# A change to a kernel

A Trainium2 kernel in raw Bass. Each change is traced through the code before it is run; then its result is given, and at the end why.

## The inputs

From the reference program:

~~~python
kernel_name = 'mk_adaln_d2_jaxref_r8_0af8b9'
~~~

The reference program's inputs, by name, type and shape:

~~~text
L0_attn_x: float32 [4, 1024, 128]
L0_attn_qkv_w: float32 [128, 384]
L0_attn_qkv_b: float32 [384]
L0_attn_out_w: float32 [128, 128]
L0_attn_out_b: float32 [128]
L0_attn_proj: float32 [16, 8, 64]
L0_ffn_Wr: float32 [128, 64]
L0_ffn_br: float32 [64]
L0_ffn_Wup: float32 [64, 128, 32]
L0_ffn_bup: float32 [64, 32]
L0_ffn_Wgate: float32 [64, 128, 32]
L0_ffn_bgate: float32 [64, 32]
L0_ffn_Wdown: float32 [64, 32, 128]
L0_ffn_bdown: float32 [64, 128]
L0_c: float32 [4, 128]
L0_wmod: float32 [128, 768]
L1_attn_W_qkv: float32 [384, 128]
L1_attn_W_out: float32 [128, 128]
L1_attn_b_out: float32 [128]
L1_ffn_w_gate: float32 [352, 128]
L1_ffn_w_up: float32 [352, 128]
L1_ffn_w_down: float32 [128, 352]
L1_c: float32 [4, 128]
L1_wmod: float32 [128, 768]
~~~

## The kernel

This version passes the check below. Parts that the changes do not touch are left out, as marked.

~~~python
from contextlib import ExitStack
import concourse.bass as bass
from concourse import mybir
F32 = mybir.dt.float32
F16 = mybir.dt.float16
BF16 = mybir.dt.bfloat16
U32 = mybir.dt.uint32
ALU = mybir.AluOpType
ACT = mybir.ActivationFunctionType
AX = mybir.AxisListType
ds = bass.ds
P = 128
NB = 4
L = 1024
T = NB * L
ST = 512
NC = L // P
WS = 64.0
NH, HD, MF = 16, 8, 64
E, HH = 64, 32
GS, NG = 64, T // 64
BUDGET = NG * 16
EBLK = E * HH // P
FS = 32768.0
LN_EPS = 1e-5
FIRST = 1
# ... lines 27 to 30 left out
    def __init__(self, eng, sem, turn=None, per=0, first=0):
        self.eng, self.sem, self.turn, self.per, self.n, self.first = eng, sem, turn, per, 0, first
# ... lines 33 to 39 left out
def split_mm(nc, out, w_hi, w_lo, x_hi, x_lo, start=True, stop=True):
    nc.tensor.matmul(out, w_hi, x_hi, start=start, stop=False)
    nc.tensor.matmul(out, w_lo, x_hi, start=False, stop=False)
    return nc.tensor.matmul(out, w_hi, x_lo, start=False, stop=stop)
# ... lines 44 to 49 left out
    step(nc.vector.tensor_reduce(sc, blocks(src), AX.X, ALU.max, apply_absolute_value=True))
# ... lines 51 to 64 left out
def program(nc, x, qkv_w, qkv_b, out_w, out_b, proj, Wr, br, Wup, bup, Wgate, bgate, Wdown, bdown,
            c0, wmod0, W_qkv1, W_out1, b_out1, w_gate, w_up, w_down, c1, wmod1, out):
    hidden = nc.dram_tensor("hidden", (P, T // ST, EBLK, ST), F32, kind="Internal").ap()
# ... lines 68 to 70 left out
    with ctx:
# ... lines 72 to 86 left out
            def sem(name):
                taken.append(stage.enter_context(nc.semaphore(name)))
                return taken[-1]
            stage.callback(clear)
            return sem, stand
        banks = ctx.enter_context(nc.psum_tensor("bank", [P, 8, ST], F32))
        bank = [banks[:, i, :] for i in range(8)]
        XT = sb("XT", [P, T])
        Hhi, Hlo = sb("Hhi", [P, T], F16), sb("Hlo", [P, T], F16)
# ... lines 96 to 111 left out
        RS = sb("RS", [P, T // 2])
        keys = sb("keys", [P, T // 2])
        F2 = sb("F2", [P, T], F16)
        Wu = [sb(f"Wu{j}", [P, E * HH], F16) for j in "hl"]
        Wg = [sb(f"Wg{j}", [P, E * HH], F16) for j in "hl"]
        Wd = sb("Wd", [P, EBLK, P])
        bu, bg = sb("bu", [P, EBLK]), sb("bg", [P, EBLK])
        bd = [sb(f"bd{j}", [P, P], F16) for j in "hl"]
        spread = sb("spread", [P, EBLK, P], F16)
        ones16 = sb("ones16", [P, P], F16)
# ... lines 122 to 125 left out
        def layer_norm_steps(tag, tmp, sem, l, j0, h32=None):
            NJ = 4
            def tb(name, dt=F32):
                return [tmp.enter_context(nc.sbuf_tensor(f"{tag}_{name}{j}", [P, ST], dt)) for j in range(NJ)]
# ... lines 130 to 201 left out
        with ExitStack() as tmp:
            sem, _ = scoped(tmp)
            ln_sem, ln_stand = scoped(tmp)
            def tb(name, shape, dt=F32):
                return tmp.enter_context(nc.sbuf_tensor(name, shape, dt))
# ... lines 207 to 392 left out
        SORTED_RUN = L // 2
# ... lines 394 to 422 left out
        class Router:
            def __init__(self, tag, tmp, sem):
                def tb(name, shape):
                    return tmp.enter_context(nc.sbuf_tensor(f"{tag}_{name}", shape, F32))
# ... lines 427 to 440 left out
            def variance(self, pe, ps, u):
                pe.wait_ge(*self.done(u, "sq"))
                nc.tensor.matmul(ps, mean_w[:], self.sq[:], start=True, stop=True).then_inc(self.s["var"], 1)
            def logits(self, pe, ps, s, u):
                pe.wait_ge(*self.done(u, "lo"))
                for k in range(4):
                    tk = slice(s * ST + k * P, s * ST + k * P + P)
                    m = split_mm(nc, ps[:, k * E:(k + 1) * E], Hhi[:, tk], Hlo[:, tk], Wrs[0][:], Wrs[1][:])
                m.then_inc(self.s["r"], 1)
            def scores_back(self, pe, ps, u):
                pe.wait_ge(*self.done(u, "pr"))
                for k in range(2):
                    t = nc.tensor.transpose(ps[:, k * P:(k + 1) * P],
                                            self.pr[:, 2 * k:2 * k + 2, :].rearrange("p c e -> p (c e)"), ident[:])
                t.then_inc(self.s["t"], 1)
# ... lines 456 to 460 left out
            def inverse_root(self, act, ps, u):
                if u > 0:
                    act.wait_ge(*self.done(u - 1, "xn"))
                act.wait_ge(*self.done(u, "var"))
                nc.scalar.activation(self.rs[:], ps, ACT.Ln, bias=eps_ln[:]).then_inc(self.s["ln"], 1)
                act.wait_ge(*self.done(u, "ln"))
                nc.scalar.activation(self.rs[:], self.rs[:], ACT.Exp, scale=-0.5).then_inc(self.s["rs"], 1)
# ... lines 468 to 492 left out
                nc.vector.tensor_tensor(Hlo[:, own], self.hf[:], Hhi[:, own], ALU.subtract).then_inc(self.s["lo"], 1)
            def less_maximum(self, dve, ps, u):
                step = Chain(dve, self.s["dve"], u, 4, FIRST)
                lg = self.pr
                if u > 0:
                    dve.wait_ge(*self.done(u - 1, "t"))
                dve.wait_ge(*self.done(u, "r"))
                step(nc.vector.scalar_tensor_tensor(
                    lg[:], ps[:, 0:4 * E].rearrange("p (c e) -> p c e", e=E), 1.0 / WS,
                    brb[:].unsqueeze(1).to_broadcast([P, 4, E]), ALU.mult, ALU.add))
                step(nc.vector.tensor_reduce(self.mx[:], lg[:], AX.X, ALU.max))
                nc.vector.tensor_tensor(lg[:], lg[:], self.mx[:].unsqueeze(2).to_broadcast([P, 4, E]),
                                        ALU.subtract).then_inc(self.s["lg"], 1)
# ... lines 506 to 513 left out
            def take_scores(self, dve, ps, s, u):
                dve.wait_ge(*self.done(u, "t"))
                nc.vector.tensor_copy(RS[:, s * 256:(s + 1) * 256], ps[:, 0:256]).then_inc(self.s["td"], 1)
        def causal_attention():
            NCH, NU = T // P, T // ST
            with ExitStack() as tmp:
                sem, stand = scoped(tmp)
                def tb(name, shape):
                    return tmp.enter_context(nc.sbuf_tensor("att_" + name, shape, F32))
# ... lines 523 to 540 left out
                rt = Router("att_rt", tmp, sem)
# ... lines 542 to 554 left out
                with nc.Block() as block:
# ... lines 556 to 561 left out
                    def _(pe):
                        def project(s):
                            cols = slice(s * ST, (s + 1) * ST)
# ... lines 565 to 614 left out
                        def state(t):
                            pe.wait_ge(*keys_out(t + 1))
                            pe.wait_ge(s_["vd"], FIRST + t // 4 + 1)
                            for h in range(NH):
                                half, p = h % 2, h // 2
# ... lines 620 to 653 left out
                        def chunk(t):
# ... lines 655 to 668 left out
                            if ph == 3:
                                if s + 1 < NU:
                                    pe.wait_ge(s_["vd"], FIRST + s + 2)
                                if s > 0:
                                    pe.wait_ge(*rt.logits_taken(s - 1))
# ... lines 674 to 720 left out
                    def _(act):
                        def projected(s):
                            if s > 1:
                                act.wait_ge(s_["kt"], FIRST + 2 * (4 * s - 4))
                            for i, dst in enumerate((q, k)):
                                act.wait_ge(s_["qk"], FIRST + 2 * s + i + 1)
                                nc.scalar.activation(dst[s % 2][:], psX[i], ACT.Identity, bias=bqk[:, i:i + 1],
                                                     scale=1.0 / WS).then_inc(s_["qke"], 1)
# ... lines 729 to 754 left out
                        def gated(s):
                            act.wait_ge(s_["Y"], FIRST + s + 1)
                            act.wait_ge(s_["xu"], FIRST + s)
                            nc.scalar.activation(yt[:], psM, ACT.Identity, bias=ga_bo[:, 0, s // 2:s // 2 + 1],
                                                 scale=mod[:, 0, 2, s // 2:s // 2 + 1]).then_inc(s_["yd"], 1)
# ... lines 760 to 795 left out
                    def _(dve):
                        def values(s):
# ... lines 798 to 802 left out
                            nc.vector.scalar_tensor_tensor(
                                v1[:, s % 2, :, :, 0:HD], psM.rearrange("p (c h e) -> p c h e", h=NH, e=HD), 1.0 / WS,
                                bv[:].rearrange("p (h e) -> p h e", e=HD).unsqueeze(1).to_broadcast([P, 4, NH, HD]),
                                ALU.mult, ALU.add).then_inc(s_["vd"], 1)
# ... lines 807 to 813 left out
                        def state(t):
                            dve.wait_ge(s_["S"], states(t) + 1)
                            dve.wait_ge(*chunks_out(t))
                            if t % NC == 0:
                                ins = nc.vector.tensor_copy(Ss[t % 2][:], psM[:, 256:ST])
                            else:
                                dve.wait_ge(s_["Sv"], states(t))
                                ins = nc.vector.tensor_tensor(Ss[t % 2][:], Ss[(t - 1) % 2][:], psM[:, 256:ST], ALU.add)
                            ins.then_inc(s_["Sv"], 1)
                        def divide(t):
# ... lines 824 to 826 left out
                            nc.vector.tensor_scalar(den[:], res[:, :, HD], 1e-6, None, ALU.add).then_inc(s_["den"], 1)
# ... lines 828 to 833 left out
                        def add_x(s):
                            cols = slice(s * ST, (s + 1) * ST)
                            dve.wait_ge(s_["yd"], FIRST + s + 1)
                            nc.vector.tensor_tensor(XT[:, cols], XT[:, cols], yt[:], ALU.add).then_inc(s_["xu"], 1)
# ... lines 838 to 852 left out
                        def chunk(t):
# ... lines 854 to 874 left out
                            if ph == 2:
                                if s + 1 < NU:
                                    values(s + 1)
                                if s > 0:
                                    rt.less_maximum(dve, psM, s - 1)
                            if ph == 3 and s > 0:
                                rt.take_scores(dve, psX[0], s - 1, s - 1)
                        values(0)
                        for t in range(NCH):
                            chunk(t)
                        divide(NCH - 1)
                        add_x(NU - 1)
        def route():
            ITEMS = T // ST * EBLK
            SHIFTS = (27, 23, 19, 15, 11, 7, 3, 0)
# ... lines 890 to 914 stand in the diff
                same_half = tb("same_half", [P, P], F16)
# ... lines 916 to 946 stand in the diff
                        a, z = slice(0, E), slice(E, P)
                        step(nc.gpsimd.memset(first_half[a, z], 1.0))
                        for h, o in ((a, z), (z, a)):
                            step(nc.gpsimd.memset(same_half[h, h], 1.0))
                            step(nc.gpsimd.memset(below[h, h], 1.0))
                            step(nc.gpsimd.affine_select(out=below[h, h], in_=below[h, h], compare_op=ALU.is_gt,
                                                         fill=0.0, base=0, pattern=[[1, E]], channel_multiplier=-1))
                            step(nc.gpsimd.memset(swap[h, o], 1.0))
                            step(nc.gpsimd.affine_select(out=swap[h, o], in_=swap[h, o], compare_op=ALU.is_equal,
                                                         fill=0.0, base=0, pattern=[[-1, E]], channel_multiplier=1))
                            step(nc.gpsimd.memset(same_e[h, :], 1.0))
                            step(nc.gpsimd.affine_select(out=same_e[h, :], in_=same_e[h, :], compare_op=ALU.is_equal,
# ... lines 959 to 1035 stand in the diff
                        for r in range(ROUNDS):
                            pe.wait_ge(s_cnt, FIRST + r + 1)
                            nc.tensor.matmul(bank[0][:, 0:16], ones16[:], cnt[:], start=True,
                                             stop=True).then_inc(s_tot, 1)
                            n = (r + 1) * IN_ROUNDS // ROUNDS - r * IN_ROUNDS // ROUNDS
# ... lines 1041 to 1078 stand in the diff
                            dve.wait_ge(s_pc, FIRST + N_MASKS)
                            nc.vector.tensor_scalar(bits[:, r, :], kk[:], float(1 << shift), None, ALU.mult)
                        for i in range(len(SORT_LOCAL)):
                            sort_local(dve, last, s_sort, FIRST, pads, (rt.done(0, "td"),), i, i + 1)
                            products(1)
                        dve.wait_ge(s_sort, FIRST + len(SORT_LOCAL))
                        cur, at = key[0], 0
                        def exchange(size, flip, cols=slice(0, W)):
                            nonlocal cur, at
                            at = 1 - at
                            step(compare_exchange(key[at][:, cols], cur[:, cols], size, flip))
                            cur = key[at]
                        for size, flip in MERGE:
                            exchange(size, flip, slice(2 * SORTED_RUN, W))
                            products(2)
                        assert at == 0
                        exchange(W, True)
                        products(2)
                        for size, _ in MERGE:
                            exchange(size, False)
                            if size > 2:
                                products(2)
                        assert at == 1
                        nc.vector.drain().then_inc(s_top, 1)
                        products(BY_DVE - made_n)
                        dve.wait_ge(s_sw, FIRST + 32)
                        nc.vector.tensor_tensor(key[0][0:E, :], key[1][0:E, :], other[0:E, ::-1], ALU.max)
                        step(nc.vector.tensor_tensor(key[0][E:P, :], key[1][E:P, :], other[E:P, ::-1], ALU.min))
                        cur, at = key[0], 0
                        m = W
                        while m > GS:
# ... lines 1110 to 1171 stand in the diff
                sem, stand = scoped(tmp)
                def tb(name, n, shape=[P, ST]):
                    return [tmp.enter_context(nc.sbuf_tensor(f"ex_{name}{j}", shape, F32)) for j in range(n)]
                pg, hh = tb("pg", 4, [P, 2, ST]), tb("hh", 4)
                rec, y = tb("rec", 2), tb("y", 1)[0]
                sq, rs, xn, hf = (tb(n, 1)[0] for n in ("sq", "rs", "xn", "hf"))
                psW, psY, psD = bank[0:4], bank[4:6], bank[6]
                psC, psV = bank[7], bank[6]
                s_W, s_hh, s_dn = ([sem(f"ex_{n}{j}") for j in range(4)] for n in ("W", "hh", "dn"))
                s_pg = [sem(f"ex_pg{i}") for i in range(4)]
                s_D, s_dd, s_rec, s_y, s_x = (sem("ex_" + n) for n in ("D", "dd", "rec", "y", "x"))
                s_cen, s_sq, s_var, s_ln, s_rs, s_xn, s_h, s_hi, s_lo = (
                    sem("ex_" + n) for n in ("cen", "sq", "var", "ln", "rs", "xn", "h", "hi", "lo"))
                def upto(eng, s, n):
                    if not isinstance(n, int) or n > 0:
                        eng.wait_ge(s, FIRST + n)
# ... lines 1188 to 1194 left out
                with nc.Block() as block:
                    @block.sync
                    def _(sp):
# ... lines 1198 to 1200 left out
                        def buffer_used(t, i):
                            for k in (2 * i, 2 * i + 1):
                                sp.wait_ge(s_hh[k % 4], FIRST + t * 4 + k // 4 + 1)
# ... lines 1204 to 1216 left out
                    def _(pe):
# ... lines 1218 to 1222 left out
                        def variance(t):
                            upto(pe, s_sq, t + 1)
                            nc.tensor.matmul(psV[:, :], mean_w[:], sq[:], start=True, stop=True).then_inc(s_var, 1)
                        def tile(t, j, b, before):
                            cols = ds(t * ST, ST)
                            for k in range(EBLK + AHEAD):
# ... lines 1229 to 1241 left out
                                if k >= AHEAD:
                                    n = k - AHEAD
                                    upto(pe, s_hh[n % 4], t * 4 + n // 4 + 1)
                                    nc.tensor.matmul(psY[j][:, :], Wd[:, n, :], hh[n % 4][:], start=False,
                                                     stop=n == EBLK - 1).then_inc(s_dn[n % 4], 1)
# ... lines 1247 to 1255 left out
                    def _(act):
                        def normal(t, b):
# ... lines 1258 to 1260 left out
                            nc.scalar.activation(rs[:], psV[:, :], ACT.Ln, bias=eps_ln[:]).then_inc(s_ln, 1)
                            upto(act, s_ln, t + 1)
                            nc.scalar.activation(rs[:], rs[:], ACT.Exp, scale=-0.5).then_inc(s_rs, 1)
                            upto(act, s_xn, t + 1)
                            act.nop(nofuse=True)
                            nc.scalar.activation(Hhi[:, ds(t * ST, ST)], xn[:], ACT.Identity,
                                                 bias=mod[:, 1, 0, ds(b, 1)],
                                                 scale=mod[:, 1, 1, ds(b, 1)]).then_inc(s_hi, 1)
# ... lines 1269 to 1275 left out
                    def _(dve):
                        def normalise(t, b):
# ... lines 1278 to 1282 left out
                            nc.vector.tensor_scalar(hf[:], xn[:], mod[:, 1, 1, ds(b, 1)], mod[:, 1, 0, ds(b, 1)],
                                                    ALU.mult, ALU.add).then_inc(s_h, 1)
                        def h_low(t):
                            own = ds(t * ST, ST)
                            upto(dve, s_hi, t + 1)
                            upto(dve, s_h, t + 1)
                            nc.vector.tensor_tensor(Hlo[:, own], hf[:], Hhi[:, own], ALU.subtract).then_inc(s_lo, 1)
                        def tile(t, j, b, before):
                            cols = ds(t * ST, ST)
                            for k in range(EBLK):
# ... lines 1293 to 1303 left out
                                if k in (2, 4, 6, 8):
                                    part = slice((k // 2 - 1) * P, k // 2 * P)
                                    upto(dve, s_dd, t + 1)
                                    nc.vector.reciprocal(rec[1][:, part], rec[0][:, part]).then_inc(s_rec, 1)
# ... lines 1308 to 1315 left out
                            nc.vector.scalar_tensor_tensor(XT[:, cols], y[:], mod[:, 0, 5, ds(b, 1)],
                                                           XT[:, cols], ALU.mult, ALU.add).then_inc(s_x, 1)
# ... lines 1318 to 1320 left out
        def linear_attention():
            EPS = 1e-6
            NT, CH = T // ST, ST // P
            with ExitStack() as tmp:
                sem, stand = scoped(tmp)
                def tb(name, shape):
                    return tmp.enter_context(nc.sbuf_tensor("la_" + name, shape, F32))
# ... lines 1328 to 1332 left out
                at, atT, ot = ([tb(f"{n}{j}", [P, ST]) for j in range(2)] for n in ("at", "atT", "ot"))
# ... lines 1334 to 1336 left out
                s_nd, s_dn, s_rd, s_at, s_t, s_tc, s_o, s_ot, s_x = (
                    sem("la_" + n) for n in ("nd", "dn", "rd", "at", "t", "tc", "o", "ot", "x"))
                def upto(eng, s, n):
                    if n > 0:
                        eng.wait_ge(s, FIRST + n)
                stand()
                psQ, psKV, psA = bank[0:2], bank[2:6], bank[6]
                with nc.Block() as block:
# ... lines 1345 to 1349 left out
                    def _(pe):
                        pe.wait_ge(s_one, FIRST + 4)
                        with pe.Fori(0, NB) as b:
                            for c in range(NC + 2):
# ... lines 1354 to 1360 left out
                                if c in (1, 5):
                                    j = c // 4
                                    cols = ds(b * L + j * ST, ST)
                                    pe.wait_ge(s_qd[j], FIRST + b)
                                    split_mm(nc, psQ[j][:, :], W1[0][:, 0:P], W1[1][:, 0:P], Hhi[:, cols],
                                             Hlo[:, cols]).then_inc(s_q[j], 1)
# ... lines 1367 to 1400 left out
                with nc.Block() as block:
# ... lines 1402 to 1434 left out
                    def _(act):
                        for t in range(NT + 1):
# ... lines 1437 to 1440 left out
                            if t > 0:
# ... lines 1442 to 1444 left out
                                nc.scalar.activation(ot[n % 2][:], psO[n % 2][:, :], ACT.Identity,
                                                     bias=ga_bo[:, 1, b:b + 1],
                                                     scale=mod[:, 1, 2, b:b + 1]).then_inc(s_ot, 1)
                    @block.vector
                    def _(dve):
                        for t in range(NT + 2):
# ... lines 1451 to 1463 left out
                            if t > 1:
                                own = slice((t - 2) * ST, (t - 1) * ST)
                                upto(dve, s_ot, t - 1)
                                nc.vector.tensor_tensor(XT[:, own], XT[:, own], ot[t % 2][:], ALU.add).then_inc(s_x, 1)
        def fp4_network():
            CH = ST // P
            NT = T // ST
            with ExitStack() as tmp:
                sem, stand = scoped(tmp)
                def tb(name, shape, dt=F32):
                    return tmp.enter_context(nc.sbuf_tensor("ff_" + name, shape, dt))
# ... lines 1475 to 1483 left out
                psG, psU = (bank[2], bank[4]), (bank[3], bank[5])
# ... lines 1485 to 1499 left out
                with nc.Block() as block:
                    @block.tensor
                    def _(pe):
# ... lines 1503 to 1520 left out
                        def hidden_back(t):
                            upto(pe, s_hq, t + 1)
                            for k, n in enumerate(NBLK):
                                upto(pe, s_e3, t * 3 + k)
                                for c in range(CH):
                                    at = c * I_FF + k * P
# ... lines 1527 to 1711 left out
~~~

## The check

Each version is built for the chip and then run in the instruction-level simulator with its race detector on. The run must end, and the outputs must be finite and agree with the reference within bounds. A version can fail by a data race, a semaphore race, a deadlock, NaN or inf, wrong values, a read of memory that it has not written, or a refusal by the build. The simulator fills memory that was never written with NaN and refuses most reads of bytes that still belong to an earlier tile.

## Change 1, to the kernel above

~~~diff
--- before.py
+++ after.py
@@ -890,25 +890,27 @@
             ROUNDS = len(SHIFTS)
             AT_SWAP = len(SORT_LOCAL) + 2 * len(MERGE) + 2 * len(MERGE)
             BY_DVE = AT_SWAP + 10
-            IN_ROUNDS = 12
+            IN_ROUNDS, AHEAD = 12, 9
+            NU_, NGT, NM = 9, 6, 4
             W = T // 2
             with ExitStack() as tmp:
                 sem, stand = scoped(tmp)
                 def tb(name, shape, dt=F32):
                     return tmp.enter_context(nc.sbuf_tensor("so_" + name, shape, dt))
                 other = tb("other", [P, W])
-                G, gmin = tb("G", [P, 32]), tb("gmin", [P, 32])
+                gmin = tb("gmin", [P, 32])
                 kk, th = tb("kk", [P, 16]), tb("th", [P, 16])
-                lo = tb("lo", [P, 1])
                 bits = tb("bits", [P, 8, 16], U32)
                 cmp_, cnt = tb("cmp", [P, 16, 32], BF16), tb("cnt", [P, 16], F16)
                 ok = tb("ok", [P, 16])
                 key = [keys, tb("key1", [P, W])]
                 gt, eq, sel = tb("gt", [P, 32], F16), tb("eq", [P, 32], F16), tb("sel", [P, 32], F16)
-                K, h01, ne = tb("K", [P, 1]), tb("h01", [P, 1]), tb("ne", [P, 1])
-                cum, pre, gm = tb("cum", [P, 32]), tb("pre", [P, 32]), tb("gm", [P, 32])
+                h01, ne, lo_s, cum = tb("h01", [P, 1]), tb("ne", [P, 1]), tb("lo", [P, 1]), tb("cum", [P, 32])
                 zero32 = tb("zero32", [P, 32])
-                vh, vo, v = tb("vh", [P, 1]), tb("vo", [P, 1]), tb("v", [P, 1])
+                vv, v = tb("vv", [P, 2]), tb("v", [P, 1])
+                above_v = tb("above_v", [P, W])
+                scr = bank[7]
+                G, lo, pre, gm, chosen = (scr[:, 32 * i:32 * i + n] for i, n in enumerate((32, 1, 32, 32, 32)))
                 cg, cg16, need = tb("cg", [P, 1]), tb("cg16", [P, 1], F16), tb("need", [P, 1])
                 ends, nd = tb("ends", [P, 16], F16), tb("nd", [P, 16])
                 below = tb("below", [P, P], F16)
@@ -916,31 +918,34 @@
                 first_half = tb("first_half", [P, P], F16)
                 same_e = tb("same_e", [P, P], F16)
                 swap = tb("swap", [P, P], F16)
-                u = [tb(f"u{i}", [P, ST]) for i in range(4)]
-                g = [tb(f"g{q}", [P, ST]) for q in range(2)]
-                made = [tb(f"made{i}", [P, ST]) for i in range(4)]
-                psU, psG = bank[4:6], bank[6:8]
-                s_U, s_G, s_u, s_g, s_made = ([sem(f"so_{n}{q}") for q in range(2)] for n in ("U", "G", "u", "g", "made"))
-                s_store = [sem(f"so_store{i}") for i in range(4)]
+                u = [tb(f"u{i}", [P, ST]) for i in range(NU_)]
+                g = [tb(f"g{i}", [P, ST]) for i in range(NGT)]
+                made = [tb(f"made{i}", [P, ST]) for i in range(NM)]
+                psU, psG = bank[1:4], bank[4:7]
+                s_U, s_G, s_u, s_g, s_made = (sem(f"so_{n}") for n in ("U", "G", "u", "g", "made"))
+                s_store = [sem(f"so_store{i}") for i in range(NM)]
                 fhi, flo = tb("fhi", [P, W], F16), tb("flo", [P, W], F16)
                 s_pc, s_dve, s_top = sem("so_pc"), sem("so_dve"), sem("so_top")
                 s_sw, s_cnt, s_tot = sem("so_sw"), sem("so_cnt"), sem("so_tot")
                 s_eq, s_pe, s_sel, s_ne = (sem("so_" + n) for n in ("eq", "pe", "sel", "ne"))
-                s_vh, s_vo, s_cg, s_cgt, s_ends, s_ofs, s_f, s_f2 = (
-                    sem("so_" + n) for n in ("vh", "vo", "cg", "cgt", "ends", "ofs", "f", "f2"))
-                N_MASKS = 23
+                s_fl, s_fd, s_vh, s_vo, s_cg, s_cgt, s_ends, s_ofs, s_f, s_f2 = (
+                    sem("so_" + n) for n in ("fl", "fd", "vh", "vo", "cg", "cgt", "ends", "ofs", "f", "f2"))
+                N_MASKS = 22
                 last, LAST = NB - 1, T // ST - 1
                 rt = Router("so_rt", tmp, sem)
                 pads = [tb(f"pad{i}", [P, SORTED_RUN]) for i in range(2)]
                 s_sort = sem("so_sort")
-                def gates_copied(m):
-                    return max(0, m // 2 - (BY_DVE - m % 2 + 1) // 2)
+                def gate_taken(eng, m):
+                    if m >= BY_DVE:
+                        eng.wait_ge(s_g, FIRST + m - BY_DVE + 1)
+                    elif m >= 0:
+                        eng.wait_ge(s_made, FIRST + m + 1)
                 stand(dma=s_store)
                 with nc.allow_low_precision("counts up to 2048, exact in float16"), nc.Block() as block:
                     @block.gpsimd
                     def _(pool):
                         step = Chain(pool, s_pc, first=FIRST)
-                        for m in (below, same_half, first_half, same_e, swap, zero32, lo):
+                        for m in (below, same_half, first_half, same_e, swap, zero32):
                             step(nc.gpsimd.memset(m[:], 0.0))
                         step(nc.gpsimd.iota(kk[:], pattern=[[1, 16]], base=0, channel_multiplier=0,
                                             allow_small_or_imprecise_dtypes=True))
@@ -959,77 +964,79 @@
                                                          fill=0.0, base=0, pattern=[[0, 2], [-1, E]],
                                                          channel_multiplier=1))
                         assert step.n == N_MASKS
+                        pool.wait_ge(s_cnt, FIRST + 1)
                         for m in range(BY_DVE, ITEMS):
-                            q = m % 2
-                            pool.wait_ge(s_g[q], FIRST + gates_copied(m) + 1)
-                            pool.wait_ge(s_store[m % 4], 16 + 16 * (m // 4))
-                            nc.gpsimd.tensor_tensor(made[m % 4][:], u[m % 4][:], g[q][:],
-                                                    ALU.mult).then_inc(s_made[q], 1)
+                            pool.wait_ge(s_g, FIRST + m - BY_DVE + 1)
+                            pool.wait_ge(s_store[m % NM], 16 + 16 * (m // NM))
+                            nc.gpsimd.tensor_tensor(made[m % NM][:], u[m % NU_][:], g[(m - BY_DVE) % NGT][:],
+                                                    ALU.mult).then_inc(s_made, 1)
                     @block.scalar
                     def _(act):
                         rt.square(act, bank[0], 0)
-                        rt.inverse_root(act, bank[1], 0)
+                        rt.inverse_root(act, bank[7], 0)
                         rt.h_high(act, LAST, 0)
                         rt.exponent(act, 0)
                         for m in range(ITEMS):
-                            q, k = m % 2, m % EBLK
-                            act.wait_ge(s_U[q], FIRST + m // 2 + 1)
-                            if m > 3:
-                                act.wait_ge(s_made[q], FIRST + m // 2 - 1)
-                            nc.scalar.activation(u[m % 4][:], psU[q][:, :], ACT.Silu, bias=bu[:, k:k + 1],
-                                                 scale=1.0 / WS).then_inc(s_u[q], 1)
-                            if m >= BY_DVE:
-                                act.wait_ge(s_G[q], FIRST + m // 2 + 1)
-                                act.wait_ge(s_made[q], FIRST + m // 2)
-                                act.wait_ge(s_u[q], FIRST + m // 2 + 1)
-                                nc.scalar.activation(g[q][:], psG[q][:, :], ACT.Identity,
-                                                     bias=bg[:, k:k + 1]).then_inc(s_g[q], 1)
+                            k, n = m % EBLK, m - BY_DVE
+                            act.wait_ge(s_U, FIRST + m + 1)
+                            if m >= NU_:
+                                act.wait_ge(s_made, FIRST + m - NU_ + 1)
+                            nc.scalar.activation(u[m % NU_][:], psU[m % 3][:, :], ACT.Silu, bias=bu[:, k:k + 1],
+                                                 scale=1.0 / WS).then_inc(s_u, 1)
+                            if n >= 0:
+                                act.wait_ge(s_G, FIRST + m + 1)
+                                act.wait_ge(s_u, FIRST + m + 1)
+                                if n >= NGT:
+                                    act.wait_ge(s_made, FIRST + m - NGT + 1)
+                                nc.scalar.activation(g[n % NGT][:], psG[m % 3][:, :], ACT.Identity,
+                                                     bias=bg[:, k:k + 1]).then_inc(s_g, 1)
+                            if n == 24:
+                                act.wait_ge(s_vh, FIRST + 1)
+                                act.dma_start(vv[0:E, 1:2], vv[E:P, 0:1]).then_inc(s_vo, 16)
+                                act.dma_start(vv[E:P, 1:2], vv[0:E, 0:1]).then_inc(s_vo, 16)
+                        for i in range(2):
+                            cols = slice(i * W // 2, (i + 1) * W // 2)
+                            act.wait_ge(s_fd, FIRST + i + 1)
+                            nc.scalar.activation(fhi[:, cols], other[:, cols], ACT.Identity, scale=FS).then_inc(s_f, 1)
                     @block.sync
                     def _(sp):
                         def store(first, last):
                             for m in range(first, last):
-                                sp.wait_ge(s_made[m % 2], FIRST + m // 2 + 1)
-                                sp.dma_start(hidden[:, m // EBLK, m % EBLK, :], made[m % 4][:]).then_inc(s_store[m % 4], 16)
+                                sp.wait_ge(s_made, FIRST + m + 1)
+                                sp.dma_start(hidden[:, m // EBLK, m % EBLK, :], made[m % NM][:]).then_inc(s_store[m % NM], 16)
                         store(0, AT_SWAP)
                         sp.wait_ge(s_top, FIRST + 1)
                         sp.dma_start(other[0:E, :], key[1][E:P, :]).then_inc(s_sw, 16)
                         sp.dma_start(other[E:P, :], key[1][0:E, :]).then_inc(s_sw, 16)
-                        store(AT_SWAP, BY_DVE + IN_ROUNDS)
-                        sp.wait_ge(s_vh, FIRST + 1)
-                        sp.dma_start(vo[0:E, :], vh[E:P, :]).then_inc(s_vo, 16)
-                        sp.dma_start(vo[E:P, :], vh[0:E, :]).then_inc(s_vo, 16)
-                        store(BY_DVE + IN_ROUNDS, BY_DVE + IN_ROUNDS + 9)
-                        for part, src in ((0, fhi), (1, flo)):
-                            sp.wait_ge(s_f, FIRST + part + 1)
+                        store(AT_SWAP, ITEMS)
+                        for part, src, s in ((0, fhi, s_f), (1, flo, s_fl)):
+                            sp.wait_ge(s, FIRST + 2)
                             for half in range(2):
                                 dst = F2[E * part:E * part + E, :].rearrange("p (c a t) -> p c a t", a=2, t=P)
                                 sp.dma_start(dst[:, :, half, :], src[E * half:E * half + E, :].rearrange(
                                     "p (c t) -> p c t", t=P)).then_inc(s_f2, 16)
-                        store(BY_DVE + IN_ROUNDS + 9, ITEMS)
                         sp.wait_ge(s_f2, FIRST + 64)
-                        for i in range(4):
-                            sp.wait_ge(s_store[i], 16 + 16 * (T // ST * EBLK // 4))
+                        for i in range(NM):
+                            sp.wait_ge(s_store[i], 16 + 16 * (ITEMS // NM))
                     @block.tensor
                     def _(pe):
                         rt.centre(pe, bank[0], LAST, 0)
-                        rt.variance(pe, bank[1], 0)
+                        rt.variance(pe, bank[7], 0)
                         def up_and_gate(first, last):
                             for m in range(first, last):
-                                q, tile, k = m % 2, m // EBLK, m % EBLK
+                                tile, k = m // EBLK, m % EBLK
                                 cols, w = slice(tile * ST, tile * ST + ST), slice(k * P, k * P + P)
-                                pe.wait_ge(s_u[q], FIRST + m // 2)
-                                split_mm(nc, psU[q][:, :], Wu[0][:, w], Wu[1][:, w], Hhi[:, cols],
-                                         Hlo[:, cols]).then_inc(s_U[q], 1)
-                                if m - 2 < BY_DVE:
-                                    pe.wait_ge(s_made[q], FIRST + m // 2)
-                                else:
-                                    pe.wait_ge(s_g[q], FIRST + gates_copied(m))
-                                split_mm(nc, psG[q][:, :], Wg[0][:, w], Wg[1][:, w], Hhi[:, cols],
-                                         Hlo[:, cols]).then_inc(s_G[q], 1)
+                                if m > 2:
+                                    pe.wait_ge(s_u, FIRST + m - 2)
+                                split_mm(nc, psU[m % 3][:, :], Wu[0][:, w], Wu[1][:, w], Hhi[:, cols],
+                                         Hlo[:, cols]).then_inc(s_U, 1)
+                                gate_taken(pe, m - 3)
+                                split_mm(nc, psG[m % 3][:, :], Wg[0][:, w], Wg[1][:, w], Hhi[:, cols],
+                                         Hlo[:, cols]).then_inc(s_G, 1)
                         up_and_gate(0, 2)
-                        rt.logits(pe, bank[2], LAST, 0)
-                        rt.scores_back(pe, bank[3], 0)
-                        at = BY_DVE
+                        rt.logits(pe, bank[7], LAST, 0)
+                        rt.scores_back(pe, bank[0], 0)
+                        at = BY_DVE + AHEAD
                         up_and_gate(2, at)
                         pe.wait_ge(s_pc, FIRST + N_MASKS)
                         pe.wait_ge(*rt.done(0, "td"))
@@ -1041,38 +1048,38 @@
                             up_and_gate(at, at + n)
                             at += n
                         pe.wait_ge(s_eq, FIRST + 1)
-                        nc.tensor.matmul(bank[1][:, 0:32], ones16[:], gt[:], start=True, stop=True)
-                        nc.tensor.matmul(bank[1][:, 32:64], below[:], eq[:], start=True, stop=True)
-                        nc.tensor.matmul(bank[1][:, 64:96], same_half[:], eq[:], start=True, stop=True)
-                        nc.tensor.matmul(bank[1][:, 96:128], first_half[:], eq[:], start=True, stop=True).then_inc(s_pe, 1)
-                        up_and_gate(at, at + 2)
+                        nc.tensor.matmul(bank[0][:, 0:32], ones16[:], gt[:], start=True, stop=True)
+                        nc.tensor.matmul(bank[0][:, 32:64], first_half[:], eq[:], start=True, stop=True)
+                        nc.tensor.matmul(bank[0][:, 64:96], below[:], eq[:], start=True, stop=True)
+                        nc.tensor.matmul(bank[0][:, 96:128], same_half[:], eq[:], start=True, stop=True).then_inc(s_pe, 1)
+                        up_and_gate(at, at + 1)
                         pe.wait_ge(s_sel, FIRST + 1)
-                        nc.tensor.matmul(bank[2][:, 0:32], same_e[:], sel[:], start=True, stop=True).then_inc(s_ne, 1)
-                        up_and_gate(at + 2, at + 5)
+                        nc.tensor.matmul(bank[0][:, 128:160], same_e[:], sel[:], start=True, stop=True).then_inc(s_ne, 1)
+                        up_and_gate(at + 1, at + 4)
                         pe.wait_ge(s_cg, FIRST + 1)
-                        nc.tensor.matmul(bank[3][:, 0:1], same_e[:], cg16[:], start=True, stop=True).then_inc(s_cgt, 1)
-                        up_and_gate(at + 5, at + 7)
+                        nc.tensor.matmul(bank[0][:, 160:161], same_e[:], cg16[:], start=True, stop=True).then_inc(s_cgt, 1)
+                        up_and_gate(at + 4, at + 7)
                         pe.wait_ge(s_ends, FIRST + 1)
-                        nc.tensor.matmul(bank[0][:, 0:16], swap[:], ends[:], start=True, stop=True).then_inc(s_ofs, 1)
+                        nc.tensor.matmul(bank[0][:, 176:192], swap[:], ends[:], start=True, stop=True).then_inc(s_ofs, 1)
                         up_and_gate(at + 7, ITEMS)
                     @block.vector
                     def _(dve):
                         rt.take_centred(dve, bank[0], 0)
                         rt.normalise(dve, LAST, 0)
                         rt.h_low(dve, LAST, 0)
-                        rt.less_maximum(dve, bank[2], 0)
+                        rt.less_maximum(dve, bank[7], 0)
                         rt.divide_by_sum(dve, 0)
-                        rt.take_scores(dve, bank[3], LAST, 0)
+                        rt.take_scores(dve, bank[0], LAST, 0)
                         made_n = 0
                         def products(n):
                             nonlocal made_n
                             for m in range(made_n, made_n + n):
-                                q, k = m % 2, m % EBLK
-                                dve.wait_ge(s_G[q], FIRST + m // 2 + 1)
-                                dve.wait_ge(s_u[q], FIRST + m // 2 + 1)
-                                dve.wait_ge(s_store[m % 4], 16 + 16 * (m // 4))
-                                nc.vector.scalar_tensor_tensor(made[m % 4][:], psG[q][:, :], bg[:, k:k + 1],
-                                                               u[m % 4][:], ALU.add, ALU.mult).then_inc(s_made[q], 1)
+                                k = m % EBLK
+                                dve.wait_ge(s_G, FIRST + m + 1)
+                                dve.wait_ge(s_u, FIRST + m + 1)
+                                dve.wait_ge(s_store[m % NM], 16 + 16 * (m // NM))
+                                nc.vector.scalar_tensor_tensor(made[m % NM][:], psG[m % 3][:, :], bg[:, k:k + 1],
+                                                               u[m % NU_][:], ALU.add, ALU.mult).then_inc(s_made, 1)
                             made_n += n
                         step = Chain(dve, s_dve, first=FIRST)
                         for r, shift in enumerate(SHIFTS):
@@ -1110,62 +1117,67 @@
                             exchange(m, False)
                             m //= 2
                         groups = cur[:].rearrange("p (g k) -> p g k", k=GS)
-                        step(nc.vector.tensor_reduce(G[:], groups, AX.X, ALU.add))
+                        step(nc.vector.memset(lo, 0.0))
+                        step(nc.vector.tensor_reduce(G, groups, AX.X, ALU.add))
                         step(nc.vector.tensor_reduce(gmin[:], groups, AX.X, ALU.min))
                         dve.wait_ge(s_pc, FIRST + N_MASKS)
                         for r in range(ROUNDS):
-                            step(nc.vector.tensor_tensor(th[:].bitcast(U32), lo[:].bitcast(U32).to_broadcast([P, 16]),
+                            step(nc.vector.tensor_tensor(th[:].bitcast(U32), lo.bitcast(U32).to_broadcast([P, 16]),
                                                          bits[:, r, :], ALU.bitwise_or))
-                            step(nc.vector.tensor_tensor(cmp_[:], G[:].unsqueeze(1).to_broadcast([P, 16, 32]),
+                            step(nc.vector.tensor_tensor(cmp_[:], G.unsqueeze(1).to_broadcast([P, 16, 32]),
                                                          th[:].unsqueeze(2).to_broadcast([P, 16, 32]), ALU.is_ge))
                             nc.vector.tensor_reduce(cnt[:], cmp_[:], AX.X, ALU.add).then_inc(s_cnt, 1)
                             dve.wait_ge(s_tot, FIRST + r + 1)
                             step(nc.vector.scalar_tensor_tensor(ok[:], bank[0][:, 0:16], float(BUDGET), th[:],
                                                                 ALU.is_ge, ALU.mult))
-                            step(nc.vector.tensor_reduce(lo[:], ok[:], AX.X, ALU.max))
-                        step(nc.vector.tensor_scalar(gt[:], G[:], lo[:], None, ALU.is_gt))
-                        nc.vector.tensor_scalar(eq[:], G[:], lo[:], None, ALU.is_equal).then_inc(s_eq, 1)
+                            step(nc.vector.tensor_reduce(lo if r < ROUNDS - 1 else lo_s[:], ok[:], AX.X, ALU.max))
+                        nc.vector.tensor_scalar(gt[:], G, lo_s[:], None, ALU.is_gt)
+                        nc.vector.tensor_scalar(eq[:], G, lo_s[:], None, ALU.is_equal).then_inc(s_eq, 1)
                         dve.wait_ge(s_eq, FIRST + 1)
                         dve.wait_ge(s_pe, FIRST + 1)
-                        step(nc.vector.tensor_reduce(K[:], bank[1][:, 0:32], AX.X, ALU.add))
-                        step(nc.vector.tensor_scalar(K[:], K[:], -1.0, float(BUDGET), ALU.mult, ALU.add))
-                        step(nc.vector.tensor_reduce(h01[:], bank[1][:, 96:128], AX.X, ALU.add))
-                        step(nc.vector.tensor_tensor_scan(cum[:], bank[1][:, 64:96], zero32[:], 0.0, ALU.add, ALU.add))
-                        step(nc.vector.tensor_tensor(cum[:], cum[:], bank[1][:, 64:96], ALU.subtract))
-                        step(nc.vector.scalar_tensor_tensor(pre[:], bank[1][:, 32:64], h01[:], cum[:], ALU.add, ALU.add))
-                        step(nc.vector.scalar_tensor_tensor(pre[:], pre[:], K[:], eq[:], ALU.is_lt, ALU.mult))
-                        nc.vector.tensor_tensor(sel[:], pre[:], gt[:], ALU.add).then_inc(s_sel, 1)
-                        dve.wait_ge(s_sel, FIRST + 1)
-                        step(nc.vector.tensor_scalar(gm[:], sel[:], -2.0, 2.0, ALU.mult, ALU.add))
-                        step(nc.vector.tensor_tensor(gm[:], gm[:], gmin[:], ALU.max))
-                        nc.vector.tensor_reduce(vh[:], gm[:], AX.X, ALU.min).then_inc(s_vh, 1)
+                        step(nc.vector.tensor_reduce(h01[:], bank[0][:, 0:64], AX.X, ALU.add))
+                        step(nc.vector.tensor_tensor_scan(cum[:], bank[0][:, 96:128], zero32[:], 0.0, ALU.add, ALU.add))
+                        step(nc.vector.tensor_tensor(cum[:], cum[:], bank[0][:, 96:128], ALU.subtract))
+                        step(nc.vector.scalar_tensor_tensor(pre, bank[0][:, 64:96], h01[:], cum[:], ALU.add, ALU.add))
+                        step(nc.vector.scalar_tensor_tensor(pre, pre, float(BUDGET), eq[:], ALU.is_lt, ALU.mult))
+                        nc.vector.tensor_tensor(sel[:], pre, gt[:], ALU.add).then_inc(s_sel, 1)
+                        step(nc.vector.tensor_tensor(chosen, pre, gt[:], ALU.add))
+                        step(nc.vector.scalar_tensor_tensor(gm, chosen, 0.0, gmin[:], ALU.is_equal, ALU.max))
+                        nc.vector.tensor_reduce(vv[:, 0:1], gm, AX.X, ALU.min).then_inc(s_vh, 1)
                         dve.wait_ge(s_ne, FIRST + 1)
-                        step(nc.vector.tensor_reduce(ne[:], bank[2][:, 0:32], AX.X, ALU.add))
+                        step(nc.vector.tensor_reduce(ne[:], bank[0][:, 128:160], AX.X, ALU.add))
                         dve.wait_ge(s_vh, FIRST + 1)
                         dve.wait_ge(s_vo, FIRST + 32)
-                        step(nc.vector.tensor_tensor(v[:], vh[:], vo[:], ALU.min))
+                        step(nc.vector.tensor_reduce(v[:], vv[:], AX.X, ALU.min))
                         step(nc.vector.tensor_scalar(key[0][:], RS[:], v[:], None, ALU.is_gt, ALU.add, accum_out=cg[:]))
-                        nc.vector.tensor_copy(cg16[:], cg[:]).then_inc(s_cg, 1)
+                        nc.vector.tensor_reduce(cg16[:], cg[:], AX.X, ALU.max).then_inc(s_cg, 1)
                         step(nc.vector.tensor_scalar(key[1][:], RS[:], v[:], None, ALU.is_equal))
                         dve.wait_ge(s_cgt, FIRST + 1)
-                        step(nc.vector.scalar_tensor_tensor(need[:], ne[:], float(GS), bank[3][:, 0:1], ALU.mult,
+                        step(nc.vector.scalar_tensor_tensor(need[:], ne[:], float(GS), bank[0][:, 160:161], ALU.mult,
                                                             ALU.subtract))
                         step(nc.vector.tensor_tensor_scan(other[:], key[1][:], key[1][:], 0.0, ALU.add, ALU.max))
                         run = other[:].rearrange("p (c t) -> p c t", t=P)
-                        nc.vector.tensor_copy(ends[:], run[:, :, P - 1]).then_inc(s_ends, 1)
+                        nc.vector.tensor_reduce(ends[:], run[:, :, P - 1:P], AX.X, ALU.max).then_inc(s_ends, 1)
+                        nc.vector.scalar_tensor_tensor(above_v[:], RS[:], v[:], RS[:], ALU.is_gt, ALU.mult)
                         dve.wait_ge(s_ofs, FIRST + 1)
-                        step(nc.vector.tensor_copy(nd[E:P, :], bank[0][E:P, 0:16]))
-                        step(nc.vector.tensor_copy(nd[0:E, 1:16], bank[0][0:E, 0:15]))
-                        step(nc.vector.memset(nd[0:E, 0:1], 0.0))
-                        step(nc.vector.tensor_scalar(nd[:], nd[:], -1.0, need[:], ALU.mult, ALU.add))
-                        step(nc.vector.tensor_tensor(run, run, nd[:].unsqueeze(2).to_broadcast([P, 16, P]), ALU.is_le))
-                        step(nc.vector.tensor_tensor(other[:], other[:], key[1][:], ALU.mult))
-                        step(nc.vector.tensor_tensor(other[:], other[:], key[0][:], ALU.add))
-                        step(nc.vector.tensor_tensor(other[:], other[:], RS[:], ALU.mult))
-                        nc.vector.tensor_scalar(fhi[:], other[:], FS, None, ALU.mult).then_inc(s_f, 1)
-                        dve.wait_ge(s_f, FIRST + 1)
-                        nc.vector.scalar_tensor_tensor(flo[:], other[:], FS, fhi[:], ALU.mult,
-                                                       ALU.subtract).then_inc(s_f, 1)
+                        nc.vector.tensor_scalar(nd[E:P, :], bank[0][E:P, 176:192], -1.0, need[E:P, :], ALU.mult, ALU.add)
+                        nc.vector.tensor_scalar(nd[0:E, 1:16], bank[0][0:E, 176:191], -1.0, need[0:E, :], ALU.mult, ALU.add)
+                        step(nc.vector.tensor_scalar(nd[0:E, 0:1], need[0:E, :], 1.0, None, ALU.mult))
+                        for half in range(2):
+                            cols = slice(half * W // 2, (half + 1) * W // 2)
+                            for c in range(8 * half, 8 * half + 8):
+                                own = slice(c * P, (c + 1) * P)
+                                ins = nc.vector.scalar_tensor_tensor(other[:, own], other[:, own], nd[:, c:c + 1],
+                                                                     key[1][:, own], ALU.is_le, ALU.mult)
+                            step(ins)
+                            step(nc.vector.scalar_tensor_tensor(other[:, cols], other[:, cols], v[:], above_v[:, cols],
+                                                                ALU.mult, ALU.add))
+                            nc.vector.drain().then_inc(s_fd, 1)
+                        for half in range(2):
+                            cols = slice(half * W // 2, (half + 1) * W // 2)
+                            dve.wait_ge(s_f, FIRST + half + 1)
+                            nc.vector.scalar_tensor_tensor(flo[:, cols], other[:, cols], FS, fhi[:, cols], ALU.mult,
+                                                           ALU.subtract).then_inc(s_fl, 1)
         def experts():
             NT, AHEAD = T // ST, 2
             with ExitStack() as tmp:
~~~

### Trace

**1. The diff, hunk by hunk.**
- Setup: `IN_ROUNDS, AHEAD = 12, 9`, with ring depths 9 (`u`), 6 (`g`) and 4 (`made`). `G, lo, pre, gm, chosen` move to PSUM bank 7. New buffers are `vv` and `above_v`; `lo_s` holds the last threshold.
- Banks: `psU` is banks 1-3 and `psG` is banks 4-6. Paired semaphores become single ones, `s_fl`/`s_fd` are added, and `N_MASKS` is 22.
- GpSimd: waits for `s_cnt`, then makes products from `BY_DVE` on.
- ScalarE: new ring waits, the two `vv` DMAs at `n == 24`, and `fhi` in halves.
- SP: one `store(AT_SWAP, ITEMS)`, then the F2 DMAs.
- PE: modulo-3 banks, a head start of 9, and counting results at separate bank 0 columns.
- DVE: selection algebra, `nd`, the tie mask per chunk, and `flo` in halves.

**2. Space.** `u` grows by 5×2048 B, `g` by 4×2048 B and `above_v` by 8192 B, about 26 KiB in all. The printed large buffers come to roughly 165 KiB against about 208 KiB usable. Lines 96-111 and the router's buffers are left out, so the total cannot be formed. It stays a residual risk.

**3. PSUM slots on PE.** Items 0, 1 and 2 use U banks 1, 2, 3 and G banks 4, 5, 6 without a wait. Item 3 waits `s_u >= FIRST+1`, so u[0] has read bank 1. `gate_taken(pe, 0)` waits `s_made >= FIRST+1`, so DVE has read bank 4. At m = BY_DVE+2 the wait is for product BY_DVE-1, and at m = BY_DVE+3 for `s_g >= FIRST+1`, the ScalarE read. The last trip, 127, waits for u and g of item 124. Every reuse follows its reader.

**4. SBUF rings.** ScalarE at m=9 overwrites u[0] after `s_made >= FIRST+1`. At n=6 it overwrites g[0] after `s_made >= FIRST+BY_DVE+1`, which is GpSimd's product BY_DVE. GpSimd indexes `g[(m - BY_DVE) % NGT]`, matching the writer's `n % NGT`. `made` keeps `s_store[m % NM] >= 16+16*(m//NM)`.

**5. Can two engines' increments of `s_made` mix?** DVE makes 0..BY_DVE-1 and GpSimd the rest. GpSimd first waits `s_cnt >= FIRST+1`, raised by the round 0 reduction, which stands after `products(BY_DVE - made_n)` on DVE. The Trainium skill's tensor-engine page calls DVE strict FIFO, and completed Chain steps lie between. DVE's increments all precede GpSimd's first, so no threshold is ambiguous.

**6. Does that late start deadlock?** Before round 0, PE runs to BY_DVE+8. That item needs u[BY_DVE+5] and `s_g >= FIRST+6`, which is n=5. ScalarE supplies n=0..5 with no GpSimd product, and blocks at n=6 only after its u. PE then reaches the count wait, and DVE gets there with items below BY_DVE only. SP's `store(0, AT_SWAP)` matches the products before the swap: one per local step, two per MERGE step, two more, and two for all but the last MERGE step. The cycle does not form.

**7. ScalarE's wait on `s_vh` at n=24.** After the rounds PE stands at BY_DVE+21. It issues +21 before `s_sel` and +22..+24 after the `sel` matmul. ScalarE can thus reach +24, and `s_vh` needs no later PE item. DVE waits for `s_vo` and PE for `s_cg` only after item +24 is issued. Is there an item +24? ITEMS = 8×16 = 128. `SORT_LOCAL` is left out; a full bitonic sort of 512 has 45 steps and a merge of 1024 has 10, which agrees with both parity asserts. That gives BY_DVE = 95, item 119, and at+7 = 123. The count is plausible, not proved.

**8. Bank 7 and bank 0 early.** `variance` writes bank 7 and `inverse_root` reads it. `logits` rewrites bank 7 after `done(u, "lo")`, downstream of that read through normalisation. `less_maximum` is its last cross-engine use, and DVE alone uses the bank afterwards. `scores_back` into bank 0 waits for "pr", and the count matmul waits for "td".

**9. Bank 0 late.** The four matmuls clear written bits, not data, and none accumulates. PE's write to columns 128:160 waits for `s_sel`, after DVE's last read of 0:128; `chosen` reads bank 7 only. The write at column 160 waits for `s_cg`, after `ne` was read with a step. Columns 176:192 wait for `s_ends`, after `need`. While PE writes there, DVE does `above_v`, all SBUF. No collision is left.

**10. Operands in PSUM.** The Trainium skill's PSUM page allows VectorE one PSUM tensor input and 4-byte writes. `th` takes lo + bits, `cmp_` takes G + th, `pre` takes bank 0 + cum then pre + eq, `sel` and `chosen` take pre + gt, `gm` takes chosen + gmin. Each has one PSUM tensor; outputs in bank 7 are fp32. `memset(lo, 0.0)` precedes the first read, and G is reduced before `cmp_`. `lo_s` is written in the last round, before `gt`.

**11. Mask count.** The dropped `lo` memset lowers 23 to 22, so `assert step.n == N_MASKS` still agrees.

**12. Selection algebra.** Formerly the test was rank < BUDGET - count(gt). Now `h01` sums columns 0:64, the gt totals plus the first-half ties, and the test is rank + count < BUDGET, the same one. Unselected groups give 1.0 instead of 2.0; softmax scores do not meaningfully exceed 1, so the minimum over selected groups is unchanged. `vv` column 0 is written by DVE, column 1 by DMAs after `s_vh`; both finish before the reduction, by `s_vo >= FIRST+32`.

**13. Tie mask.** `nd` is need minus the other half's count: c for the upper partitions, c-1 for the lower, and need alone for c=0, as before. Are the unstepped writes of `gt`, `nd` and seven chunks safe? Each is followed by a later DVE instruction whose completion is awaited before the dependent read, and DVE is FIFO. Chunks 0-7 cover columns 0:1024, chunks 8-15 the rest. Ties equal v, so mask*v + above_v equals the old mask*RS.

**14. Final split.** ScalarE reads a half after `s_fd`, while DVE writes only the other half. `flo` waits for `s_f`, and SP waits for two increments of `s_f` and `s_fl`. The maximum of 32768 fits fp16. ScalarE gets there after item 127, which needs nothing from `flo`. The F2 DMAs sum to 64.

**15. Weighing.** No printed line yields a fault. The riskiest access is the shared `s_made` count with its late GpSimd start, closed by `pool.wait_ge(s_cnt, FIRST + 1)`. Unseen space and the length of `SORT_LOCAL` remain. The forecast is a pass.

Verdict before the run: it passes the check (chance of passing: 82 in 100).

### Result

The version passed the check. It also gave the right result on a Trainium2 chip.

## Why change 1 passed

A near version failed with a semaphore race:

~~~text
SemaphoreRace: SP (I-7477) waits for semaphore $208 so_f >= 3, which can be met by Activation (I-7212) (incremented it to 2), Activation (I-7214) (incremented it to 3) and also by Activation (I-7212) (incremented it to 2), DVE (I-9353) (incremented it to 4): on hardware the wait may pass after either.
~~~

From that version to this one:

~~~diff
--- before.py
+++ after.py
@@ -929,6 +929,6 @@
                 s_sw, s_cnt, s_tot = sem("so_sw"), sem("so_cnt"), sem("so_tot")
                 s_eq, s_pe, s_sel, s_ne = (sem("so_" + n) for n in ("eq", "pe", "sel", "ne"))
-                s_fd, s_vh, s_vo, s_cg, s_cgt, s_ends, s_ofs, s_f, s_f2 = (
-                    sem("so_" + n) for n in ("fd", "vh", "vo", "cg", "cgt", "ends", "ofs", "f", "f2"))
+                s_fl, s_fd, s_vh, s_vo, s_cg, s_cgt, s_ends, s_ofs, s_f, s_f2 = (
+                    sem("so_" + n) for n in ("fl", "fd", "vh", "vo", "cg", "cgt", "ends", "ofs", "f", "f2"))
                 N_MASKS = 22
                 last, LAST = NB - 1, T // ST - 1
@@ -1010,6 +1010,6 @@
                         sp.dma_start(other[E:P, :], key[1][0:E, :]).then_inc(s_sw, 16)
                         store(AT_SWAP, ITEMS)
-                        for part, src, n in ((0, fhi, 2), (1, flo, 4)):
-                            sp.wait_ge(s_f, FIRST + n)
+                        for part, src, s in ((0, fhi, s_f), (1, flo, s_fl)):
+                            sp.wait_ge(s, FIRST + 2)
                             for half in range(2):
                                 dst = F2[E * part:E * part + E, :].rearrange("p (c a t) -> p c a t", a=2, t=P)
@@ -1178,5 +1178,5 @@
                             dve.wait_ge(s_f, FIRST + half + 1)
                             nc.vector.scalar_tensor_tensor(flo[:, cols], other[:, cols], FS, fhi[:, cols], ALU.mult,
-                                                           ALU.subtract).then_inc(s_f, 1)
+                                                           ALU.subtract).then_inc(s_fl, 1)
         def experts():
             NT, AHEAD = T // ST, 2
~~~

The easiest place to break is the final split, where ScalarE makes `fhi` in two halves and DVE makes `flo` in two halves. SP must not send `fhi` before both ScalarE halves are complete. Here `s_f` is raised only by ScalarE's two `fhi` activations and `s_fl` only by DVE's two `flo` instructions. From a base of `FIRST` = 1, `sp.wait_ge(s, FIRST + 2)` on `s_f` therefore needs both ScalarE increments (1 to 3), and on `s_fl` both DVE ones.

The near version raised `s_f` in both places. DVE's first `flo` half waits only for `FIRST + 1`, so one ScalarE and one DVE increment also reach 3. The message names that pair: Activation (I-7212) with Activation (I-7214), or Activation (I-7212) with DVE (I-9353). These are likely the two `fhi` halves and a `flo` half. SP could then copy the second half of `fhi` too early. DVE's own `dve.wait_ge(s_f, FIRST + half + 1)` at half 1 had the same weakness, which the message does not name.

The deciding rule comes from the message: a wait must not be met by alternative sets of increments. The other shared counter, `s_made`, is kept unambiguous by `pool.wait_ge(s_cnt, FIRST + 1)`: GpSimd's first increment comes after all of DVE's. How the near version behaves on a chip: not run.

The trace in hindsight. The forecast was right. Step 14 touches the deciding place with "SP waits for two increments of `s_f` and `s_fl`", but does not say that each counter has one incrementing engine; step 5 makes that argument only for `s_made`, and soundly.

Step 7 is false in "DVE waits for `s_vo` and PE for `s_cg` only after item +24 is issued". PE raises `s_ne` before items +22 to +24, so DVE can reach its `s_vo` wait before +24 is issued. Only PE's `s_cg` wait stands behind it. No cycle follows, because PE issues +24 without needing `s_vo`.

Step 2's space total and step 7's BY_DVE = 95 rested on left-out lines. The result settles that the kernel fits and that item +24 exists; it does not prove 95.

To carry over. When a result is split into halves made by two engines, list every incrementer of each completion semaphore and check that no mixed set of increments, such as one from each engine, can reach a threshold meant for two from one engine.
